# A change to a kernel

A Trainium2 kernel in raw Bass. Each change is traced through the code before it is run; then its result is given, and at the end why.

## The inputs

From the reference program:

~~~python
kernel_name = 'mk_gnn_resnorm_d4_gnn_r16_52db4a'
~~~

The reference program's inputs, by name, type and shape:

~~~text
x: float32 [6250, 64]
src: int32 [200000]
dst: int32 [200000]
edge_attr_32: float32 [200000, 32]
edge_weight: float32 [200000]
L0_gnn_W1: float32 [64, 256]
L0_gnn_al1: float32 [4, 64]
L0_gnn_ar1: float32 [4, 64]
L0_gnn_b1: float32 [4, 64]
L0_gnn_W2: float32 [64, 256]
L0_gnn_al2: float32 [4, 64]
L0_gnn_ar2: float32 [4, 64]
L0_gnn_b2: float32 [4, 64]
L1_gnn_W0: float32 [64, 64]
L1_gnn_b0: float32 [64]
L1_gnn_W1: float32 [64, 64]
L1_gnn_b1: float32 [64]
L1_gnn_W2: float32 [64, 64]
L1_gnn_b2: float32 [64]
L1_gnn_Wf: float32 [256, 64]
L1_gnn_bf: float32 [64]
L3_gnn_W1: float32 [64, 64]
L3_gnn_b1: float32 [64]
L3_gnn_We1: float32 [32, 64]
L3_gnn_be1: float32 [64]
L3_gnn_bias1: float32 [64]
L3_gnn_W2: float32 [64, 64]
L3_gnn_b2: float32 [64]
L3_gnn_We2: float32 [32, 64]
L3_gnn_be2: float32 [64]
L3_gnn_bias2: float32 [64]
L3_gnn_g1: float32 [64]
L3_gnn_beta1: float32 [64]
L3_gnn_g2: float32 [64]
L3_gnn_beta2: float32 [64]
~~~

## The kernel

This version passes the check below. Parts that the changes do not touch are left out, as marked.

~~~python
import numpy as np
import concourse.bass as bass
from concourse import mybir
from contextlib import ExitStack
F32 = mybir.dt.float32
I32 = mybir.dt.int32
F16 = mybir.dt.float16
BF16 = mybir.dt.bfloat16
ALU = mybir.AluOpType
ACT = mybir.ActivationFunctionType
AX = mybir.AxisListType
N = 6250
E = 200000
F = 64
H = 4
ED = 32
P = 128
EC = 1568
EP = P * EC
WN = 10
WG = 5
NG = 5
GN = WN * WG
BN = GN * NG
NT = BN // 2
T = N // NT
B = N // BN
NW = N // WN
NGR = N // GN
CH = 3
CAP = CH * P
WH = H * WN
TW = 3
KEY = 510
KPN = KEY // WN
REC = 5
XC = F + 1 + H
EF = ED + 2
EC3 = CH * EF
AGG = F + 1
QC = 1 + 2 * F
GS = 3
OHS = 5
KILO = 1024
TH = T // 2
NSL = 3
UNIT = 6
LOW = 2048.0
TQ = -(-WG * WH // 32)
EWS = 512.0
XTOP = 14
BK = 16
BLK = P * BK
NBLK = EP // BLK
RING = 3
LEAD = 6
HEAD = 16
STEPS = 8
BQ = 32
PER_BLOCK = STEPS * NGR // NBLK
BIG = 1.0e30
RND = 12582912.0
LN_EPS = 1e-05
BN_EPS = 1e-05
def build(nc, a):
    ctx = ExitStack()
    with ctx:
        def dram(name, shape, dt=F32):
            return nc.dram_tensor(name, shape, dt, kind="Internal").ap()
        def sem(name):
            return ctx.enter_context(nc.semaphore(name))
# ... lines 72 to 85 left out
        SB = 53000
        arena = ctx.enter_context(nc.sbuf_tensor("arena", [P, SB], F32))
# ... lines 88 to 97 left out
        def new(parts, *dims):
            off = top[0]
            top[0] += (int(np.prod(dims)) + 7) // 8 * 8
            return at(off, parts, *dims)
        x_sb = new(NT, T, F)
        dinv = new(NT, T)
# ... lines 104 to 109 left out
        ews = new(P, 4)
# ... lines 111 to 215 left out
        scl = new(P, 6, 2)
        xmax = new(P, 4)
        xd = new(NT, 2, 2, F)
        xd_hl = new(NT, 2, 2 * F).bitcast(F16).rearrange("p b (t f) -> p b t f", f=2 * F)
        aggs = new(2 * F, BN)
        assert top[0] - small_off >= NW
        wcc = new(2 * F, 3, F)
        wconv = new(2 * F, 3, F)
        wf = new(F, 4, F)
        we = new(EC3, QC)
        bconv = new(NT, 12, F)
        bsum = new(EF, 2, 2 * F)
        yc = new(NT, 2, F)
        yT = new(F, 2, BN)
        stat = new(NT, 8, F)
        colm = new(NT, 4, T)
        segb = new(EC3, BN)
        top[0] = max(top[0], fixed)
        hout = new(NT, T, F)
        per_node = new(NT, T, QC)
        xin_off = top[0]
        xin = new(NT, T, F)
# ... lines 238 to 241 left out
        sq = new(NT, T, F)
        x_one = new(NT, T, F).bitcast(F16)
        slot_off = [top[0] + i * (NG * T * GN // 2 + 6) for i in range(2)]
        top[0] += 2 * (NG * T * GN // 2 + 6)
        def weight_slot(off):
            return at(off, P, NG * T * GN // 2).bitcast(F16).rearrange("p (g l t n) -> p g l t n", g=NG, l=2, n=GN)
        def count_slot(off):
            return at(off, P, NG * T * GN // 2).bitcast(F16).rearrange("p (g t n) -> p g t n", g=NG, n=GN)
# ... lines 250 to 253 left out
        bank = [ctx.enter_context(nc.psum_tensor(f"bank{i}", [P, 512], F32)) for i in range(8)]
        def bc(ap, axis, n):
            v = ap.unsqueeze(axis)
            shape = list(v.shape)
            shape[axis] = n
            return v.to_broadcast(shape)
        S = {}
        def s(name):
            if name not in S:
                S[name] = sem(name)
            return S[name]
# ... lines 265 to 291 left out
        def edge_rows(dram_ap, off):
            return dram_ap[bass.ds(off, CAP), :].rearrange("(p c) f -> p (c f)", c=CH)
        def nodes(dram_ap):
            return dram_ap.rearrange("(t p) f -> p t f", p=NT)
        def flat(ap):
            k = len(ap.shape) - 1
            if k == 1:
                return ap
            names = "abcde"[:k]
            return ap.rearrange(f"p {' '.join(names)} -> p ({' '.join(names)})")
        def wait_reg(eng, semaphore, value):
            eng.wait_ge(semaphore, value)
            eng.sem_inc(s(f"passed_{'sp' if eng is nc.sync else 'pool'}"), 1)
# ... lines 305 to 317 left out
        def batches(eng):
            for i in rounds(eng, B // UNIT):
                for u in range(UNIT):
                    yield i, u
            yield B // UNIT, 0
        def pieces(n):
            return 2 * B if n < 3 else B
        def kept(n):
            return n in (1, 2, 4, 5)
        def way(n):
            return -1 if n % 3 == 1 else 1
# ... lines 329 to 334 left out
        def slot_uses(n, i, piece):
# ... lines 336 to 338 left out
            return slot, uses, uses + (1 - sum(1 for m in range(n + 1) if kept(m)))
        def halves(n):
            return (0, 1) if way(n) > 0 else (1, 0)
        def block_of(n, i, u):
            return i * UNIT + u if way(n) > 0 else i * -UNIT + (B - 1 - u)
        def first(b):
            return isinstance(b, int) and b == 0
        PREP = {name: i + 1 for i, name in enumerate(("wgat_cleared", "v_made", "ptr_rows_wanted", "ew_max", "ew_top", "rec_made", "ptr_made", "items_made", "pace_made"))}
        def prep_sync(sp):
            sp.dma_start(heads.bitcast(I32), a["dst_heads"].to_broadcast([NT, EC])).then_inc(s("heads_loaded"), 16)
            sp.dma_start(xT_sb, a["xT"]).then_inc(s("xT_loaded"), 16)
            sp.dma_start(src_idx, a["src"]).then_inc(s("edges_loaded"), 16)
# ... lines 351 to 439 left out
        NG_PAR = ((NG + 1) // 2, NG // 2)
        ADJ = (tuple(range(0, NG, 2)), tuple(range(1, NG, 2)))
        ADJ_BASE = (0, B * len(ADJ[0]))
# ... lines 443 to 480 left out
        LOADS = 16 * WG
        ROWS = 16 * (WG + 1)
        AHEAD = 1
# ... lines 484 to 540 left out
        def conv_weights_sync(sp):
# ... lines 542 to 548 left out
            sp.dma_start(wf, a["L1_gnn_Wf"].rearrange("(i k) f -> k i f", k=F)).then_inc(q, 16)
            for i, n in enumerate(("L1_gnn_b0", "L1_gnn_b1", "L1_gnn_b2", "L1_gnn_bf", "L3_gnn_b1", "L3_gnn_b2", "L3_gnn_bias1", "L3_gnn_bias2",
                                   "L3_gnn_g1", "L3_gnn_beta1", "L3_gnn_g2", "L3_gnn_beta2")):
                sp.dma_start(bconv[:, i, :], a[n].unsqueeze(0).to_broadcast([NT, F])).then_inc(q, 16)
            for i in range(2):
                sp.dma_start(we[0:ED, 1 + i * F:1 + (i + 1) * F], a[f"L3_gnn_We{i + 1}"]).then_inc(q, 16)
                sp.dma_start(bsum[ED:ED + 1, 0, i * F:(i + 1) * F], a[f"L3_gnn_b{i + 1}"].unsqueeze(0)).then_inc(q, 16)
                sp.dma_start(bsum[ED:ED + 1, 1, i * F:(i + 1) * F], a[f"L3_gnn_be{i + 1}"].unsqueeze(0)).then_inc(q, 16)
        CONV_W = 16 * (6 + 4 + 1 + 12 + 6)
        def extra_sync(sp, n):
            count = sp.value_load(n_items, min_val=0, max_val=NW)
            with sp.If(count > 0):
                sp.wait_ge(s("cv_done"), n + 1)
                with sp.Fori(0, B) as b:
                    sp.dma_start(c_slots[0], adj_k_d[bass.ds(b * NG, NG), :, :, :].rearrange("g p t n -> p g t n")).then_inc(s("ex_loaded"), 16)
                    wait_reg(sp, s("ex_psum"), b + ((n - 3) * B + 1))
                if kept(n):
                    again = [block_of(n, 0, j) for j in range(NSL) if slot_of(n, j) == 0][0]
                    sp.dma_start(c_slots[0], adj_c_d[again * NG:(again + 1) * NG, :, :, :].rearrange("g p t n -> p g t n")).then_inc(s("ex_again"), 16)
        def conv_sync(sp, n):
            for i, u in batches(sp):
                b = block_of(n, i, u)
                for at_, half in enumerate(halves(n) if n < 3 else (0,)):
                    piece = u * (2 if n < 3 else 1) + at_
                    if kept(n) and first(i) and piece < NSL:
                        continue
                    slot, uses, loads = slot_uses(n, i, piece)
                    if not (isinstance(uses, int) and uses == 0):
                        wait_reg(sp, cv_used[slot], uses)
                    if n < 3:
                        if n == 0 and slot == 2 and first(i):
                            sp.wait_ge(s("pn_copied"), B)
                        for g in range(NG):
                            sp.dma_start(flat(w_slots[slot][:, g]), adj_w_d[bass.ds(b * NG + g, 1), :, half, :, :, :].rearrange("g p l t n -> p (g l t n)")).then_inc(cv_loaded[slot], 16)
                    else:
                        if n == 3 and slot == 2 and first(i):
                            sp.wait_ge(s("low_free"), 1)
                        for g in range(NG):
                            sp.dma_start(flat(c_slots[slot][:, g]), adj_c_d[bass.ds(b * NG + g, 1), :, :, :].rearrange("g p t n -> p (g t n)")).then_inc(cv_loaded[slot], 16)
        @block.sync
        def _(sp):
            logit_weights_sync(sp)
            prep_sync(sp)
            gat_weights_sync(sp, 0)
            win_sync(sp, 0)
            win_overflow_sync(sp, 0)
            gat_sync(sp, 0)
            gat_weights_sync(sp, 1)
            table_sync(sp, 1)
            win_sync(sp, 1)
            adj_overflow_sync(sp)
            win_overflow_sync(sp, 1)
            gat_sync(sp, 1)
            sp.wait_ge(s("gat_done"), 2)
            for n in range(6):
                if n >= 3:
                    extra_sync(sp, n)
                conv_sync(sp, n)
            sp.wait_ge(s("cv_done"), 7)
            sp.dma_start(nodes(a["out"]), x_sb).then_inc(s("out_stored"), 16)
            sp.wait_ge(s("out_stored"), 16)
        def consts_pool(pool):
            g = nc.gpsimd
            g.iota(iota_wn, [[1, WN]], base=0, channel_multiplier=0, allow_small_or_imprecise_dtypes=True)
            g.iota(iota_key, [[1, T * WN]], base=0, channel_multiplier=0, allow_small_or_imprecise_dtypes=True)
            g.iota(iota_lo, [[1, P]], base=0, channel_multiplier=0, allow_small_or_imprecise_dtypes=True)
            g.iota(win_node, [[WN, NW]], base=0, channel_multiplier=0, allow_small_or_imprecise_dtypes=True)
            g.memset(ones, 1.0)
            g.memset(ident, 0.0).then_inc(s("pool_const"), 1)
            pool.wait_ge(s("pool_const"), 1)
            g.affine_select(out=ident, in_=ident, compare_op=ALU.not_equal, fill=1.0, base=0, pattern=[[-1, P]], channel_multiplier=1).then_inc(s("consts_made"), 1)
            g.iota(thr, [[WN * NT, 5]], base=0, channel_multiplier=WN, allow_small_or_imprecise_dtypes=True)
            g.iota(kid, [[NT, 5]], base=0, channel_multiplier=1, allow_small_or_imprecise_dtypes=True)
            g.iota(iota_nw, [[1, NW]], base=0, channel_multiplier=0, allow_small_or_imprecise_dtypes=True)
            g.memset(onesw, 1.0).then_inc(s("consts_made"), 1)
            pool.wait_ge(s("prep_step"), PREP["ptr_rows_wanted"])
            for c in range(5):
                g.indirect_dma_start(rowd[:, c, :], None, a["dst"], bass.IndirectOffsetOnAxis(ap=rowi[:, c:c + 1], axis=0)).then_inc(s("ptr_rows_here"), 16)
# ... lines 627 to 668 left out
        def _(pool):
            consts_pool(pool)
            pool.wait_ge(s("prep_step"), PREP["rec_made"])
            for layer in range(2):
                blocks_pool(pool, layer)
        v = nc.vector
        def power_of_two(d, out, value):
            v.tensor_scalar(out.bitcast(I32), value.bitcast(I32), 0x7F800000, None, ALU.bitwise_and)
            d.drain()
        def over_power(out, power, log):
            v.tensor_scalar(out.bitcast(I32), power.bitcast(I32), -1.0, float((log + 254) << 23), ALU.mult, ALU.add)
# ... lines 680 to 849 left out
        def logits(d, par, rows, er, nw, step=0):
# ... lines 851 to 1046 left out
            def logits_parts(n, t0):
                d.wait_ge(s("gat_v"), n + 1)
                e = bank[5][0:NT, 0:4 * H].rearrange("p (t k) -> p t k", k=2 * H)
                v.tensor_copy(xt[:, bass.ds(t0, 2), F + 1:XC], e[:, :, 0:H])
                v.tensor_copy(er_sb[:, bass.ds(t0, 2), :], e[:, :, H:2 * H])
                d.drain().then_inc(s("gat_xt"), 1)
# ... lines 1053 to 1070 left out
                logits_parts(B - 2, 2 * B - 4)
                logits_parts(B - 1, 2 * B - 2)
        ln_count = [0]
        def layer_norm(d):
            ln_count[0] += 1
            v.tensor_reduce(colm[:, 0, :], x_sb, AX.X, ALU.add)
            d.drain()
            v.tensor_scalar(colm[:, 0, :], colm[:, 0, :], 1.0 / F, None, ALU.mult)
            d.drain()
            v.tensor_tensor(x_sb, x_sb, bc(colm[:, 0, :], 2, F), ALU.subtract)
            d.drain()
            v.tensor_tensor(sq, x_sb, x_sb, ALU.mult)
            d.drain()
            v.tensor_reduce(colm[:, 1, :], sq, AX.X, ALU.add)
            d.drain()
            v.tensor_scalar(colm[:, 1, :], colm[:, 1, :], 1.0 / F, LN_EPS, ALU.mult, ALU.add)
            d.drain().then_inc(s("ln_var"), 1)
            d.wait_ge(s("ln_std"), ln_count[0])
            v.reciprocal(colm[:, 3, :], colm[:, 2, :])
            d.drain()
            v.tensor_tensor(x_sb, x_sb, bc(colm[:, 3, :], 2, F), ALU.mult)
            d.drain()
        def per_node_weights_vector(d):
            d.wait_ge(s("conv_w"), CONV_W)
            v.memset(we[0:ED, 0:1], 0.0)
            v.memset(we[ED:EF, :], 0.0)
            d.drain()
            v.tensor_copy(we[ED:EF, 0:1], ident[ED:EF, EF - 1:EF])
            v.tensor_tensor(we[ED:ED + 1, 1:QC], bsum[ED:ED + 1, 0, :], bsum[ED:ED + 1, 1, :], ALU.add)
            d.drain().then_inc(s("we_made"), 1)
        def degrees_vector(d):
            d.wait_ge(s("pn_evac"), B)
            v.tensor_scalar(colm[:, 3, :], per_node[:, :, 0], 1.0, None, ALU.add)
            d.drain()
            v.tensor_scalar(colm[:, 0, :], colm[:, 3, :], 0.0, None, ALU.is_gt)
            v.tensor_scalar(colm[:, 1, :], colm[:, 3, :], 1e-30, None, ALU.max)
            d.drain().then_inc(s("ln_var"), 1)
            ln_count[0] += 1
            d.wait_ge(s("ln_std"), ln_count[0])
            v.reciprocal(colm[:, 3, :], colm[:, 2, :])
            d.drain()
            v.tensor_tensor(dinv, colm[:, 3, :], colm[:, 0, :], ALU.mult)
            d.drain()
        def top_scale(d, n, x_in):
            if n in (1, 2):
                v.tensor_reduce(xmax[0:NT, 0:1], colm[:, 0, 0:B], AX.X, ALU.max)
            else:
                v.scalar_tensor_tensor(sq, x_in, -1.0, x_in, ALU.mult, ALU.max)
                d.drain()
                v.tensor_reduce(xmax[0:NT, 0:1], flat(sq), AX.X, ALU.max)
            d.drain().then_inc(s("top_x"), 1)
            k = n + 2 if n < 3 else 5
            d.wait_ge(s("top_xt"), k)
            v.tensor_reduce(xmax[0:1, 1:2], bank[6][0:1, 0:NT], AX.X, ALU.max)
            d.drain()
            v.tensor_scalar(xmax[0:1, 1:2], xmax[0:1, 1:2], 1e-30, None, ALU.max)
            d.drain().then_inc(s("top_x"), 1)
            d.wait_ge(s("top_xb"), k)
            v.tensor_copy(xmax[:, 2:3], bank[6][:, 256:257])
            d.drain()
            power_of_two(d, xmax[:, 3:4], xmax[:, 2:3])
            over_power(scl[:, n, 0:1], xmax[:, 3:4], XTOP)
            if n < 3:
                v.tensor_scalar(scl[:, n, 1:2], xmax[:, 3:4], 2.0 ** -XTOP, ews[:, 2:3], ALU.mult, ALU.mult)
            else:
                v.tensor_scalar(scl[:, n, 1:2], xmax[:, 3:4], 2.0 ** -XTOP, None, ALU.mult)
            d.drain()
        def parts_vector(d, n, x_in):
            top_scale(d, n, x_in)
            up = scl[0:NT, n, 0:1]
            for h in halves(n):
                t = slice(h * TH, (h + 1) * TH)
                v.tensor_scalar(x_one[:, t, 0:F], x_in[:, t, :], up, None, ALU.mult)
                d.drain()
                v.scalar_tensor_tensor(x_one[:, t, F:2 * F], x_in[:, t, :], up, x_one[:, t, 0:F], ALU.mult, ALU.subtract)
                d.drain().then_inc(s("x_hl"), 1)
        def ones_of(n):
            return x_alt if n == 3 else x_one
        LN_BLOCKS = 2
        def layer_norm_block(d, b, n, into):
            t2 = bass.ds(b * 2, 2)
            rows = x_sb[:, t2, :]
            count = LN_BLOCKS + (n - 2) * B
            v.tensor_reduce(colm[:, 0, t2], rows, AX.X, ALU.add)
            d.drain()
            v.tensor_scalar(colm[:, 0, t2], colm[:, 0, t2], 1.0 / F, None, ALU.mult)
            d.drain()
            v.tensor_tensor(rows, rows, bc(colm[:, 0, t2], 2, F), ALU.subtract)
            d.drain()
            v.tensor_tensor(yc, rows, rows, ALU.mult)
            d.drain()
            v.tensor_reduce(colm[:, 1, t2], yc, AX.X, ALU.add)
            d.drain()
            v.tensor_scalar(colm[:, 1, t2], colm[:, 1, t2], 1.0 / F, LN_EPS, ALU.mult, ALU.add)
            d.drain().then_inc(s("ln_var"), 1)
            d.wait_ge(s("ln_std"), b + (count + 1))
            v.reciprocal(colm[:, 3, t2], colm[:, 2, t2])
            d.drain()
            v.tensor_tensor(rows, rows, bc(colm[:, 3, t2], 2, F), ALU.mult)
            d.drain()
            v.tensor_scalar(into[:, t2, 0:F], rows, 4096.0, None, ALU.mult)
            d.drain()
            v.scalar_tensor_tensor(into[:, t2, F:2 * F], rows, 4096.0, into[:, t2, 0:F], ALU.mult, ALU.subtract)
            d.drain()
        def extra_vector(d, n):
            count = d.value_load(n_items, min_val=0, max_val=NW)
            with d.If(count > 0):
                with d.Fori(0, B) as b:
                    k = b + (n - 3) * B
                    d.wait_ge(s("ex_psum"), k + 1)
                    v.tensor_scalar(extra[:, bass.ds(b * BN, BN)], bank[6][:, 0:BN], scl[:, n, 1:2], float(KILO), ALU.mult, ALU.mult).then_inc(s("ex_done"), 1)
                d.drain()
        def conv_vector(d, n, x_in, x_out):
            def add_final(b, k):
                t2 = bass.ds(b * 2, 2)
                d.wait_ge(s("cv_f"), k + 1)
                f = bank[5][0:NT, 0:2 * F].rearrange("p (t f) -> p t f", f=F)
                if n == 0:
                    v.tensor_copy(facc[:, t2, :], f)
                else:
                    v.tensor_tensor(facc[:, t2, :], facc[:, t2, :], f, ALU.add)
                d.drain()
                if n == 2:
                    v.tensor_tensor(x_sb[:, t2, :], x_sb[:, t2, :], facc[:, t2, :], ALU.add)
                    d.drain()
                    v.tensor_tensor(x_sb[:, t2, :], x_sb[:, t2, :], bc(bconv[:, 3, :], 1, 2), ALU.add)
                    d.drain()
                    layer_norm_block(d, b, 2, ones_of(3))
            def post(b, par, k):
                t2 = bass.ds(b * 2, 2)
                if n >= 3:
                    d.wait_ge(s("cv_psum"), k + 1)
                    d.wait_ge(s("cv_y"), k)
                    v.scalar_tensor_tensor(aggs, bank[par][:, 0:BN], scl[:, n, 1:2], extra[:, bass.ds(b * BN, BN)], ALU.mult, ALU.add)
                    d.drain().then_inc(s("cv_aggc"), 1)
                d.wait_ge(s("cv_y"), k + 1)
                y = bank[2][0:NT, 0:2 * F].rearrange("p (t f) -> p t f", f=F)
                if n < 3:
                    dv = bc(dinv[:, t2], 2, F)
                    v.tensor_tensor(yc, y, dv, ALU.mult)
                    d.drain()
                    v.tensor_tensor(yc, yc, bc(bconv[:, n, :], 1, 2), ALU.add)
                    d.drain()
                    v.tensor_scalar(flat(yc), flat(yc), 0.0, None, ALU.max)
                    d.drain().then_inc(s("cv_ev"), 1)
                    if n < 2:
                        v.tensor_tensor(x_out[:, t2, :], yc, dv, ALU.mult)
                        d.drain()
                        v.tensor_reduce(colm[:, 0, bass.ds(b, 1)], x_out[:, t2, :].rearrange("p t f -> p (t f)"), AX.X, ALU.max)
                elif n == 3:
                    v.tensor_copy(x_out[:, t2, :], y)
                    d.drain().then_inc(s("cv_ev"), 1)
                    layer_norm_block(d, b, 3, ones_of(4))
                else:
                    l = n - 4
                    v.tensor_tensor(yc, y, per_node[:, t2, 1 + l * F:1 + (l + 1) * F], ALU.add)
                    d.drain().then_inc(s("cv_ev"), 1)
                    v.tensor_tensor(yc, yc, bc(bconv[:, 4 + l, :], 1, 2), ALU.add)
                    d.drain()
                    v.tensor_scalar(flat(yc), flat(yc), 0.0, None, ALU.max)
                    d.drain()
                    v.tensor_tensor(x_out[:, t2, :], yc, bc(bconv[:, 6 + l, :], 1, 2), ALU.add)
                    d.drain()
                    v.tensor_reduce(stat[:, 5, :], x_out[:, t2, :].rearrange("p t f -> p f t"), AX.X, ALU.add)
                    d.drain()
                    v.tensor_tensor(stat[:, 0, :], stat[:, 0, :], stat[:, 5, :], ALU.add)
                    d.drain()
            for i, u in batches(d):
                k = i * UNIT + (u + n * B)
# ... lines 1240 to 1243 left out
                d.drain().then_inc(s("cv_self"), 1)
                if not (first(i) and u == 0):
                    former = block_of(n, i, u) - way(n)
                    post(former, 1 - u % 2, k - 1)
                    if n < 3:
                        add_final(former, k - 1)
            if n in (2, 3):
                d.drain().then_inc(s("x_hl"), 1)
            last = block_of(n, B // UNIT, 0)
            post(last, 0, n * B + B - 1)
            if n < 3:
                add_final(last, n * B + B - 1)
            if n in (2, 3):
                d.drain().then_inc(s("x_hl"), 1)
        def batch_norm(d, z, l):
            d.drain().then_inc(s("bn_sum"), 1)
            d.wait_ge(s("bn_mean"), 2 * l + 1)
            v.tensor_scalar(stat[:, 1, :], bank[6][0:NT, 0:F], 1.0 / N, None, ALU.mult)
            d.drain()
            v.tensor_tensor(z, z, bc(stat[:, 1, :], 1, T), ALU.subtract)
            d.drain()
            v.tensor_tensor(sq, z, z, ALU.mult)
            d.drain()
            v.tensor_reduce(stat[:, 0, :], sq.rearrange("p t f -> p f t"), AX.X, ALU.add)
            d.drain().then_inc(s("bn_sum"), 1)
            d.wait_ge(s("bn_mean"), 2 * l + 2)
            v.tensor_scalar(stat[:, 2, :], bank[6][0:NT, 0:F], 1.0 / N, BN_EPS, ALU.mult, ALU.add)
            d.drain().then_inc(s("bn_var"), 1)
            d.wait_ge(s("bn_std"), l + 1)
            v.reciprocal(stat[:, 4, :], stat[:, 3, :])
            d.drain()
            v.tensor_tensor(stat[:, 4, :], stat[:, 4, :], bconv[:, 8 + 2 * l, :], ALU.mult)
            d.drain()
            v.tensor_tensor(z, z, bc(stat[:, 4, :], 1, T), ALU.mult)
            d.drain()
            v.tensor_tensor(z, z, bc(bconv[:, 9 + 2 * l, :], 1, T), ALU.add)
            d.drain()
        @block.vector
        def _(d):
# ... lines 1283 to 1301 left out
            gat_vector(d, 1)
            d.drain().then_inc(s("gat_done"), 1)
            degrees_vector(d)
            layer_norm(d)
            v.tensor_tensor(xin, x_sb, bc(dinv, 2, F), ALU.mult)
            d.drain()
            v.tensor_scalar(own_w[:, 0:NT], ident[0:NT, 0:NT], ews[0:NT, 1:2], None, ALU.mult)
            v.tensor_copy(own_c[:, 0:NT], ident[0:NT, 0:NT])
            v.tensor_copy(wcc[0:F, 0, :], ident[0:F, 0:F])
            v.tensor_copy(wcc[F:2 * F, 0, :], ident[F:2 * F, F:2 * F])
            for n in (3, 4):
                v.memset(scl[:, n, 0:1], 4096.0)
                v.memset(scl[:, n, 1:2], 1.0 / 4096.0)
            parts_vector(d, 0, xin)
            d.drain().then_inc(s("cv_done"), 1)
            conv_vector(d, 0, xin, hout)
            parts_vector(d, 1, hout)
            d.drain().then_inc(s("cv_done"), 1)
            conv_vector(d, 1, hout, xin)
            parts_vector(d, 2, xin)
            d.drain().then_inc(s("cv_done"), 1)
            conv_vector(d, 2, xin, None)
            d.sem_inc(s("low_free"), 1)
            v.memset(extra, 0.0)
            d.drain().then_inc(s("cv_done"), 1)
            extra_vector(d, 3)
            conv_vector(d, 3, None, x_sb)
            ln_count[0] += 2 * B
            v.memset(stat[:, 0, :], 0.0)
            d.drain().then_inc(s("cv_done"), 1)
            extra_vector(d, 4)
            conv_vector(d, 4, None, hout)
            batch_norm(d, hout, 0)
            parts_vector(d, 5, hout)
            d.drain().then_inc(s("cv_done"), 1)
            extra_vector(d, 5)
            v.memset(stat[:, 0, :], 0.0)
            d.drain()
            conv_vector(d, 5, hout, xin)
            batch_norm(d, xin, 1)
            v.tensor_tensor(x_sb, x_sb, xin, ALU.add)
            d.drain()
            layer_norm(d)
            d.drain().then_inc(s("cv_done"), 1)
        mm = nc.tensor.matmul
        def prep_tensor(pe):
            pe.wait_ge(s("consts_made"), 1)
            pe.wait_ge(s("prep_step"), PREP["ew_max"])
            mm(bank[6][0:1, 0:P], lhsT=ews[:, 3:4], rhs=ident, start=True, stop=True).then_inc(s("top_xt"), 1)
            pe.wait_ge(s("prep_step"), PREP["ew_top"])
            mm(bank[6][:, 256:257], lhsT=ones[0:1, :], rhs=ews[0:1, 2:3], start=True, stop=True).then_inc(s("top_xb"), 1)
            pe.wait_ge(s("xT_loaded"), 16)
            pe.wait_ge(s("prep_step"), PREP["v_made"])
            for t in range(T):
                last = mm(bank[7][0:NT, t * 2 * H:(t + 1) * 2 * H], lhsT=xT_sb[:, t * NT:(t + 1) * NT], rhs=vw[:, 0, :], start=True, stop=True)
            last.then_inc(s("el_psum"), 1)
# ... lines 1358 to 1441 left out
            def logits_parts(n):
                pe.wait_ge(s("gat_hTc"), n + 1)
                wait_some(pe, s("gat_xt"), n)
                for half in range(2):
                    last = mm(bank[5][0:NT, half * 2 * H:(half + 1) * 2 * H], lhsT=hT[:, half * NT:(half + 1) * NT], rhs=vw[:, 1, :], start=True, stop=True)
                last.then_inc(s("gat_v"), 1)
# ... lines 1448 to 1481 left out
        def by_group(out):
            return out.rearrange("p (g n) -> p g n", n=GN)
        def weighted_mms(out, n, slot, half, t):
            first_, tile = half == halves(n)[0] and t == 0, half * TH + t
            mm(by_group(out), lhsT=x_one[:, tile, :], rhs=w_slots[slot][0:NT, :, 0, t, :], start=first_, stop=False)
            return mm(by_group(out), lhsT=x_two[:, tile, :], rhs=w_slots[slot][0:NT, :, 1, t, :], start=False, stop=False)
        def count_mms(out, n, slot, t, stop=False):
            return mm(by_group(out), lhsT=ones_of(n)[:, t, :], rhs=c_slots[slot][0:NT, :, t, :], start=t == 0, stop=stop)
        def top_scale_tensor(pe, n):
            if n in (3, 4):
                return
            k = n if n < 3 else 3
            pe.wait_ge(s("top_x"), 2 * k + 1)
            mm(bank[6][0:1, 0:NT], lhsT=xmax[0:NT, 0:1], rhs=ident[0:NT, 0:NT], start=True, stop=True).then_inc(s("top_xt"), 1)
            pe.wait_ge(s("top_x"), 2 * k + 2)
            mm(bank[6][:, 256:257], lhsT=ones[0:1, :], rhs=xmax[0:1, 1:2], start=True, stop=True).then_inc(s("top_xb"), 1)
        def extra_tensor(pe, n):
            count = pe.value_load(n_items, min_val=0, max_val=NW)
            with pe.If(count > 0):
                pe.wait_ge(s("cv_done"), n + 1)
                with pe.Fori(0, B) as b:
                    k = b + (n - 3) * B
# ... lines 1504 to 1583 left out
        def _(pe):
            prep_tensor(pe)
            pe.wait_ge(s("table_made"), 1)
            for layer in range(2):
                win_tensor(pe, layer)
                if layer == 1:
                    adj_overflow_tensor(pe)
                win_overflow_tensor(pe, layer)
                gat_tensor(pe, layer)
            for n in range(6):
                top_scale_tensor(pe, n)
                if n >= 3:
                    extra_tensor(pe, n)
                conv_tensor(pe, n)
                if n >= 4:
                    batch_norm_tensor(pe, n - 4)
        act_ = nc.scalar.activation
# ... lines 1601 to 1676 left out
        def gat_scalar(act):
            def transposed(n):
                act.wait_ge(s("gat_hT"), n + 1)
                act_(hT, bank[4][0:F, 0:BN], ACT.Copy, scale=1.0 / H).then_inc(s("gat_hTc"), 1)
            for i in rounds(act, B // NG):
                for u in range(NG):
                    n = i * NG + u
                    act.wait_ge(s("gat_y"), n + 1)
                    act_(flat(yt[:, u]), flat(yv[:, u]), ACT.Tanh).then_inc(s("gat_tanh"), 1)
                    if not (first(i) and u < 1):
                        transposed(n - 1)
            transposed(B - 1)
        std_count = [0]
        def std_scalar(act):
            std_count[0] += 1
            act.wait_ge(s("ln_var"), std_count[0])
            act_(colm[:, 2, :], colm[:, 1, :], ACT.Sqrt).then_inc(s("ln_std"), 1)
        def per_node_scalar(act):
            act.wait_ge(s("we_made"), 1)
            for c in range(1, CH):
                act.dma_start(we[c * EF:(c + 1) * EF, :], we[0:EF, :]).then_inc(s("we_here"), 16)
            for b in rounds(act, B):
                act.wait_ge(s("pn_psum"), b)
                act_(segb, seg_t[:, bass.ds(b * BN, BN)], ACT.Copy).then_inc(s("pn_copied"), 1)
        def std_block(act, b, n):
            t2 = bass.ds(b * 2, 2)
# ... lines 1703 to 1709 left out
        def conv_scalar(act, n):
            def sums(par, k):
                act.wait_ge(s("cv_psum"), k + 1)
                act.wait_ge(s("cv_y"), k)
                act_(aggs, bank[par][:, 0:BN], ACT.Copy, scale=scl[:, n, 1:2]).then_inc(s("cv_aggc"), 1)
            for at_, h in enumerate(halves(n)):
                act.wait_ge(s("x_hl"), 2 * n + at_ + 1)
                t = slice(h * TH, (h + 1) * TH)
                act_(x_two[:, t, :], x_one[:, t, :], ACT.Copy, scale=1.0 / LOW).then_inc(s("x_low"), 1)
            def transposed(k):
                act.wait_ge(s("cv_yT"), k + 1)
                act.wait_ge(s("cv_f"), k)
                for i in range(2 if n == 0 else 1):
                    last = act_(yT[:, i, :], bank[3 + i][0:F, 0:BN], ACT.Copy)
                last.then_inc(s("cv_yTc"), 1)
            for i, u in batches(act):
                k = i * UNIT + u + n * B
                if not (first(i) and u == 0):
                    sums(1 - u % 2, k - 1)
                    transposed(k - 1)
                    if n == 2:
                        std_block(act, i * UNIT + u - 1, n)
            sums(0, n * B + B - 1)
            transposed(n * B + B - 1)
            if n == 2:
                std_block(act, B - 1, n)
        @block.scalar
        def _(act):
            act.wait_ge(s("el_psum"), 1)
            for layer in range(2):
                act.wait_ge(s("table_made"), layer + 1)
                act.dma_start(nodes(er_d), er_sb).then_inc(s("er_stored"), 16)
                win_scalar(act, layer)
                if layer == 1:
                    adj_overflow_scalar(act)
                win_overflow_scalar(act, layer)
                if layer == 0:
                    gat_scalar(act)
                else:
                    per_node_scalar(act)
            std_scalar(act)
            std_scalar(act)
            for n in range(6):
                if n < 3:
                    conv_scalar(act, n)
                if n == 3:
                    identity_conv_scalar(act, n)
                    std_count[0] += 2 * B
                if n >= 4:
                    act.wait_ge(s("bn_var"), n - 3)
                    act_(stat[:, 3, :], stat[:, 2, :], ACT.Sqrt).then_inc(s("bn_std"), 1)
            std_scalar(act)
_OUT = ((N, F), "float32")
def kernel(**inputs):
    import concourse.bacc as bacc
    from concourse.bass_utils import run_bass_kernel_spmd as run
    nc = bacc.Bacc("TRN2", target_bir_lowering=False, num_devices=1)
    g = {k: np.ascontiguousarray(v) for k, v in inputs.items()}
    pad = EP - E
    src = np.concatenate([g.pop("src"), np.zeros(pad, np.int32)])
    dst = np.concatenate([g.pop("dst"), np.full(pad, N + 22, np.int32)])
    ew = g.pop("edge_weight")
    ea = g.pop("edge_attr_32")
    feats = np.zeros((EP, EF), np.float32)
    feats[:E, 0:ED] = ea
    feats[:E, ED] = 1.0
    feats[:E, ED + 1] = ew
    def blocks(v):
        return np.ascontiguousarray(v.reshape(NBLK, P, BK).transpose(1, 0, 2)).reshape(P, EC)
    g["src"] = blocks(src)
    g["dst_blocks"] = blocks(dst)
    g["dst"] = dst.reshape(EC, P)
    g["dst_heads"] = np.ascontiguousarray(dst.reshape(EC, P)[:, 0]).reshape(1, EC)
    g["edge_weight"] = blocks(np.concatenate([ew, np.zeros(pad, np.float32)]))
    g["edge_features"] = feats
    g["xT"] = np.ascontiguousarray(g["x"].T)
    arrays, aps = {}, {}
    for k, v in g.items():
        arrays[f"in_{k}"] = v
        aps[k] = nc.dram_tensor(f"in_{k}", v.shape, mybir.dt.from_np(v.dtype), kind="ExternalInput").ap()
    aps["out"] = nc.dram_tensor("out_0", _OUT[0], F32, kind="ExternalOutput").ap()
    build(nc, aps)
    r = run(nc, [arrays], core_ids=[0])
    return r.results[0]["out_0"]
~~~

## The check

Each version is built for the chip and then run in the instruction-level simulator with its race detector on. The run must end, and the outputs must be finite and agree with the reference within bounds. A version can fail by a data race, a semaphore race, a deadlock, NaN or inf, wrong values, a read of memory that it has not written, or a refusal by the build. The simulator fills memory that was never written with NaN and refuses most reads of bytes that still belong to an earlier tile. The race detector takes semaphore waits and drains, with what follows from them, as order. Queue order serves between TensorE's matmuls and transposes, except in the row-tile case below; on another engine it does not order a compute instruction's write after an earlier compute instruction's read, whatever the distance. It also counts as data races, when nothing orders them, two engines on one PSUM bank and 32-partition quadrant, reads included; two matmuls from different row tiles of one tiling mode into one bank and quadrant; and two Pool instructions in which different Q7 cores both read or both write the same 16 partitions, the cores being counted from each operand's start partition. A wait on an engine's compute instruction covers its earlier compute instructions. Most reads of SBUF or PSUM bytes last written under another tensor's name are refused, padding included.

## Change 1, to the kernel above

~~~diff
--- before.py
+++ after.py
@@ -1,3 +1,4 @@
+import math
 import numpy as np
 import concourse.bass as bass
 from concourse import mybir
@@ -223,9 +224,10 @@
         wconv = new(2 * F, 3, F)
         wf = new(F, 4, F)
         we = new(EC3, QC)
-        bconv = new(NT, 12, F)
+        bconv = new(P, 12, F)
         bsum = new(EF, 2, 2 * F)
         yc = new(NT, 2, F)
+        yd = new(NT, 3, F)
         yT = new(F, 2, BN)
         stat = new(NT, 8, F)
         colm = new(NT, 4, T)
@@ -339,6 +341,8 @@
             return slot, uses, uses + (1 - sum(1 for m in range(n + 1) if kept(m)))
         def halves(n):
             return (0, 1) if way(n) > 0 else (1, 0)
+        def half(h):
+            return slice(h * TH, (h + 1) * TH)
         def block_of(n, i, u):
             return i * UNIT + u if way(n) > 0 else i * -UNIT + (B - 1 - u)
         def first(b):
@@ -549,7 +553,7 @@
             sp.dma_start(wf, a["L1_gnn_Wf"].rearrange("(i k) f -> k i f", k=F)).then_inc(q, 16)
             for i, n in enumerate(("L1_gnn_b0", "L1_gnn_b1", "L1_gnn_b2", "L1_gnn_bf", "L3_gnn_b1", "L3_gnn_b2", "L3_gnn_bias1", "L3_gnn_bias2",
                                    "L3_gnn_g1", "L3_gnn_beta1", "L3_gnn_g2", "L3_gnn_beta2")):
-                sp.dma_start(bconv[:, i, :], a[n].unsqueeze(0).to_broadcast([NT, F])).then_inc(q, 16)
+                sp.dma_start(bconv[:, i, :], a[n].unsqueeze(0).to_broadcast([P, F])).then_inc(q, 16)
             for i in range(2):
                 sp.dma_start(we[0:ED, 1 + i * F:1 + (i + 1) * F], a[f"L3_gnn_We{i + 1}"]).then_inc(q, 16)
                 sp.dma_start(bsum[ED:ED + 1, 0, i * F:(i + 1) * F], a[f"L3_gnn_b{i + 1}"].unsqueeze(0)).then_inc(q, 16)
@@ -604,9 +608,10 @@
                 if n >= 3:
                     extra_sync(sp, n)
                 conv_sync(sp, n)
-            sp.wait_ge(s("cv_done"), 7)
-            sp.dma_start(nodes(a["out"]), x_sb).then_inc(s("out_stored"), 16)
-            sp.wait_ge(s("out_stored"), 16)
+            for h in range(2):
+                sp.wait_ge(s("cv_done"), 7 + h)
+                sp.dma_start(nodes(a["out"])[:, half(h), :], x_sb[:, half(h), :]).then_inc(s("out_stored"), 16)
+            sp.wait_ge(s("out_stored"), 32)
         def consts_pool(pool):
             g = nc.gpsimd
             g.iota(iota_wn, [[1, WN]], base=0, channel_multiplier=0, allow_small_or_imprecise_dtypes=True)
@@ -1071,24 +1076,25 @@
                 logits_parts(B - 2, 2 * B - 4)
                 logits_parts(B - 1, 2 * B - 2)
         ln_count = [0]
-        def layer_norm(d):
+        def layer_norm(d, t):
             ln_count[0] += 1
-            v.tensor_reduce(colm[:, 0, :], x_sb, AX.X, ALU.add)
-            d.drain()
-            v.tensor_scalar(colm[:, 0, :], colm[:, 0, :], 1.0 / F, None, ALU.mult)
-            d.drain()
-            v.tensor_tensor(x_sb, x_sb, bc(colm[:, 0, :], 2, F), ALU.subtract)
-            d.drain()
-            v.tensor_tensor(sq, x_sb, x_sb, ALU.mult)
-            d.drain()
-            v.tensor_reduce(colm[:, 1, :], sq, AX.X, ALU.add)
-            d.drain()
-            v.tensor_scalar(colm[:, 1, :], colm[:, 1, :], 1.0 / F, LN_EPS, ALU.mult, ALU.add)
+            rows = x_sb[:, t, :]
+            v.tensor_reduce(colm[:, 0, t], rows, AX.X, ALU.add)
+            d.drain()
+            v.tensor_scalar(colm[:, 0, t], colm[:, 0, t], 1.0 / F, None, ALU.mult)
+            d.drain()
+            v.tensor_tensor(rows, rows, bc(colm[:, 0, t], 2, F), ALU.subtract)
+            d.drain()
+            v.tensor_tensor(sq[:, t, :], rows, rows, ALU.mult)
+            d.drain()
+            v.tensor_reduce(colm[:, 1, t], sq[:, t, :], AX.X, ALU.add)
+            d.drain()
+            v.tensor_scalar(colm[:, 1, t], colm[:, 1, t], 1.0 / F, LN_EPS, ALU.mult, ALU.add)
             d.drain().then_inc(s("ln_var"), 1)
             d.wait_ge(s("ln_std"), ln_count[0])
-            v.reciprocal(colm[:, 3, :], colm[:, 2, :])
-            d.drain()
-            v.tensor_tensor(x_sb, x_sb, bc(colm[:, 3, :], 2, F), ALU.mult)
+            v.reciprocal(colm[:, 3, t], colm[:, 2, t])
+            d.drain()
+            v.tensor_tensor(rows, rows, bc(colm[:, 3, t], 2, F), ALU.mult)
             d.drain()
         def per_node_weights_vector(d):
             d.wait_ge(s("conv_w"), CONV_W)
@@ -1098,6 +1104,20 @@
             v.tensor_copy(we[ED:EF, 0:1], ident[ED:EF, EF - 1:EF])
             v.tensor_tensor(we[ED:ED + 1, 1:QC], bsum[ED:ED + 1, 0, :], bsum[ED:ED + 1, 1, :], ALU.add)
             d.drain().then_inc(s("we_made"), 1)
+            for i in range(2):
+                v.scalar_tensor_tensor(aggs[:, i * F:(i + 1) * F], bconv[:, 8 + i, :], -1.0, bconv[:, 8 + i, :], ALU.mult, ALU.max)
+            d.drain()
+            for i in range(2):
+                v.tensor_reduce(xmax[:, i:i + 1], aggs[:, i * F:(i + 1) * F], AX.X, ALU.max)
+            d.drain()
+            v.scalar_tensor_tensor(xmax[:, 2:3], xmax[:, 0:1], float(math.ceil(math.sqrt(N))), xmax[:, 1:2], ALU.mult, ALU.add)
+            d.drain()
+            v.tensor_scalar(xmax[:, 2:3], xmax[:, 2:3], 1e-30, None, ALU.max)
+            d.drain()
+            power_of_two(d, xmax[:, 3:4], xmax[:, 2:3])
+            over_power(scl[:, 5, 0:1], xmax[:, 3:4], XTOP)
+            v.tensor_scalar(scl[:, 5, 1:2], xmax[:, 3:4], 2.0 ** -XTOP, None, ALU.mult)
+            d.drain()
         def degrees_vector(d):
             d.wait_ge(s("pn_evac"), B)
             v.tensor_scalar(colm[:, 3, :], per_node[:, :, 0], 1.0, None, ALU.add)
@@ -1111,15 +1131,15 @@
             d.drain()
             v.tensor_tensor(dinv, colm[:, 3, :], colm[:, 0, :], ALU.mult)
             d.drain()
-        def top_scale(d, n, x_in):
-            if n in (1, 2):
+        def top_scale(d, n):
+            if n == 0:
+                v.tensor_reduce(xmax[0:NT, 0:1], dinv, AX.X, ALU.max)
+                d.drain()
+                v.tensor_scalar(xmax[0:NT, 0:1], xmax[0:NT, 0:1], math.sqrt(F), None, ALU.mult)
+            else:
                 v.tensor_reduce(xmax[0:NT, 0:1], colm[:, 0, 0:B], AX.X, ALU.max)
-            else:
-                v.scalar_tensor_tensor(sq, x_in, -1.0, x_in, ALU.mult, ALU.max)
-                d.drain()
-                v.tensor_reduce(xmax[0:NT, 0:1], flat(sq), AX.X, ALU.max)
             d.drain().then_inc(s("top_x"), 1)
-            k = n + 2 if n < 3 else 5
+            k = n + 2
             d.wait_ge(s("top_xt"), k)
             v.tensor_reduce(xmax[0:1, 1:2], bank[6][0:1, 0:NT], AX.X, ALU.max)
             d.drain()
@@ -1130,23 +1150,21 @@
             d.drain()
             power_of_two(d, xmax[:, 3:4], xmax[:, 2:3])
             over_power(scl[:, n, 0:1], xmax[:, 3:4], XTOP)
-            if n < 3:
-                v.tensor_scalar(scl[:, n, 1:2], xmax[:, 3:4], 2.0 ** -XTOP, ews[:, 2:3], ALU.mult, ALU.mult)
-            else:
-                v.tensor_scalar(scl[:, n, 1:2], xmax[:, 3:4], 2.0 ** -XTOP, None, ALU.mult)
-            d.drain()
+            v.tensor_scalar(scl[:, n, 1:2], xmax[:, 3:4], 2.0 ** -XTOP, ews[:, 2:3], ALU.mult, ALU.mult)
+            d.drain()
+        def parts_half(d, n, x_in, t):
+            up = scl[0:NT, n, 0:1]
+            v.tensor_scalar(x_one[:, t, 0:F], x_in[:, t, :], up, None, ALU.mult)
+            d.drain()
+            v.scalar_tensor_tensor(x_one[:, t, F:2 * F], x_in[:, t, :], up, x_one[:, t, 0:F], ALU.mult, ALU.subtract)
+            d.drain().then_inc(s("x_hl"), 1)
         def parts_vector(d, n, x_in):
-            top_scale(d, n, x_in)
-            up = scl[0:NT, n, 0:1]
+            top_scale(d, n)
             for h in halves(n):
-                t = slice(h * TH, (h + 1) * TH)
-                v.tensor_scalar(x_one[:, t, 0:F], x_in[:, t, :], up, None, ALU.mult)
-                d.drain()
-                v.scalar_tensor_tensor(x_one[:, t, F:2 * F], x_in[:, t, :], up, x_one[:, t, 0:F], ALU.mult, ALU.subtract)
-                d.drain().then_inc(s("x_hl"), 1)
+                parts_half(d, n, x_in, half(h))
         def ones_of(n):
             return x_alt if n == 3 else x_one
-        LN_BLOCKS = 2
+        LN_BLOCKS = 3
         def layer_norm_block(d, b, n, into):
             t2 = bass.ds(b * 2, 2)
             rows = x_sb[:, t2, :]
@@ -1193,10 +1211,10 @@
                 if n == 2:
                     v.tensor_tensor(x_sb[:, t2, :], x_sb[:, t2, :], facc[:, t2, :], ALU.add)
                     d.drain()
-                    v.tensor_tensor(x_sb[:, t2, :], x_sb[:, t2, :], bc(bconv[:, 3, :], 1, 2), ALU.add)
+                    v.tensor_tensor(x_sb[:, t2, :], x_sb[:, t2, :], bc(bconv[0:NT, 3, :], 1, 2), ALU.add)
                     d.drain()
                     layer_norm_block(d, b, 2, ones_of(3))
-            def post(b, par, k):
+            def post(b, par, k, foremost=False):
                 t2 = bass.ds(b * 2, 2)
                 if n >= 3:
                     d.wait_ge(s("cv_psum"), k + 1)
@@ -1209,7 +1227,7 @@
                     dv = bc(dinv[:, t2], 2, F)
                     v.tensor_tensor(yc, y, dv, ALU.mult)
                     d.drain()
-                    v.tensor_tensor(yc, yc, bc(bconv[:, n, :], 1, 2), ALU.add)
+                    v.tensor_tensor(yc, yc, bc(bconv[0:NT, n, :], 1, 2), ALU.add)
                     d.drain()
                     v.tensor_scalar(flat(yc), flat(yc), 0.0, None, ALU.max)
                     d.drain().then_inc(s("cv_ev"), 1)
@@ -1225,15 +1243,26 @@
                     l = n - 4
                     v.tensor_tensor(yc, y, per_node[:, t2, 1 + l * F:1 + (l + 1) * F], ALU.add)
                     d.drain().then_inc(s("cv_ev"), 1)
-                    v.tensor_tensor(yc, yc, bc(bconv[:, 4 + l, :], 1, 2), ALU.add)
+                    v.tensor_tensor(yc, yc, bc(bconv[0:NT, 4 + l, :], 1, 2), ALU.add)
                     d.drain()
                     v.tensor_scalar(flat(yc), flat(yc), 0.0, None, ALU.max)
                     d.drain()
-                    v.tensor_tensor(x_out[:, t2, :], yc, bc(bconv[:, 6 + l, :], 1, 2), ALU.add)
-                    d.drain()
-                    v.tensor_reduce(stat[:, 5, :], x_out[:, t2, :].rearrange("p t f -> p f t"), AX.X, ALU.add)
-                    d.drain()
-                    v.tensor_tensor(stat[:, 0, :], stat[:, 0, :], stat[:, 5, :], ALU.add)
+                    v.tensor_tensor(x_out[:, t2, :], yc, bc(bconv[0:NT, 6 + l, :], 1, 2), ALU.add)
+                    d.drain()
+                    if foremost:
+                        v.tensor_tensor(stat[:, 6, :], x_out[:, t2, :][:, 0, :], x_out[:, t2, :][:, 1, :], ALU.add)
+                        d.drain()
+                        v.tensor_scalar(stat[:, 6, :], stat[:, 6, :], 0.5, None, ALU.mult)
+                        d.drain()
+                    v.tensor_tensor(yc, x_out[:, t2, :], bc(stat[:, 6, :], 1, 2), ALU.subtract)
+                    d.drain()
+                    v.tensor_tensor(yd[:, 0:2, :], yc, yc, ALU.mult)
+                    v.tensor_tensor(yd[:, 2, :], yc[:, 0, :], yc[:, 1, :], ALU.add)
+                    d.drain()
+                    v.tensor_tensor(yd[:, 0, :], yd[:, 0, :], yd[:, 1, :], ALU.add)
+                    v.tensor_tensor(stat[:, 7, :], stat[:, 7, :], yd[:, 2, :], ALU.add)
+                    d.drain()
+                    v.tensor_tensor(stat[:, 5, :], stat[:, 5, :], yd[:, 0, :], ALU.add)
                     d.drain()
             for i, u in batches(d):
                 k = i * UNIT + (u + n * B)
@@ -1244,7 +1273,7 @@
                 d.drain().then_inc(s("cv_self"), 1)
                 if not (first(i) and u == 0):
                     former = block_of(n, i, u) - way(n)
-                    post(former, 1 - u % 2, k - 1)
+                    post(former, 1 - u % 2, k - 1, first(i) and u == 1)
                     if n < 3:
                         add_final(former, k - 1)
             if n in (2, 3):
@@ -1255,16 +1284,23 @@
                 add_final(last, n * B + B - 1)
             if n in (2, 3):
                 d.drain().then_inc(s("x_hl"), 1)
-        def batch_norm(d, z, l):
+        def clear_sums(d):
+            v.memset(stat[:, 5, :], 0.0)
+            v.memset(stat[:, 7, :], 0.0)
+        def batch_norm_factors(d, l):
+            v.scalar_tensor_tensor(stat[:, 0, :], stat[:, 6, :], float(T), stat[:, 7, :], ALU.mult, ALU.add)
+            v.tensor_scalar(stat[:, 7, :], stat[:, 7, :], 2.0, None, ALU.mult)
             d.drain().then_inc(s("bn_sum"), 1)
             d.wait_ge(s("bn_mean"), 2 * l + 1)
             v.tensor_scalar(stat[:, 1, :], bank[6][0:NT, 0:F], 1.0 / N, None, ALU.mult)
             d.drain()
-            v.tensor_tensor(z, z, bc(stat[:, 1, :], 1, T), ALU.subtract)
-            d.drain()
-            v.tensor_tensor(sq, z, z, ALU.mult)
-            d.drain()
-            v.tensor_reduce(stat[:, 0, :], sq.rearrange("p t f -> p f t"), AX.X, ALU.add)
+            v.tensor_tensor(stat[:, 6, :], stat[:, 6, :], stat[:, 1, :], ALU.subtract)
+            d.drain()
+            v.scalar_tensor_tensor(stat[:, 7, :], stat[:, 6, :], float(T), stat[:, 7, :], ALU.mult, ALU.add)
+            d.drain()
+            v.tensor_tensor(stat[:, 7, :], stat[:, 7, :], stat[:, 6, :], ALU.mult)
+            d.drain()
+            v.tensor_tensor(stat[:, 0, :], stat[:, 5, :], stat[:, 7, :], ALU.add)
             d.drain().then_inc(s("bn_sum"), 1)
             d.wait_ge(s("bn_mean"), 2 * l + 2)
             v.tensor_scalar(stat[:, 2, :], bank[6][0:NT, 0:F], 1.0 / N, BN_EPS, ALU.mult, ALU.add)
@@ -1272,11 +1308,16 @@
             d.wait_ge(s("bn_std"), l + 1)
             v.reciprocal(stat[:, 4, :], stat[:, 3, :])
             d.drain()
-            v.tensor_tensor(stat[:, 4, :], stat[:, 4, :], bconv[:, 8 + 2 * l, :], ALU.mult)
-            d.drain()
-            v.tensor_tensor(z, z, bc(stat[:, 4, :], 1, T), ALU.mult)
-            d.drain()
-            v.tensor_tensor(z, z, bc(bconv[:, 9 + 2 * l, :], 1, T), ALU.add)
+            v.tensor_tensor(stat[:, 4, :], stat[:, 4, :], bconv[0:NT, 8 + 2 * l, :], ALU.mult)
+            d.drain()
+            v.tensor_tensor(stat[:, 1, :], stat[:, 1, :], stat[:, 4, :], ALU.mult)
+            d.drain()
+            v.tensor_tensor(stat[:, 1, :], bconv[0:NT, 9 + 2 * l, :], stat[:, 1, :], ALU.subtract)
+            d.drain()
+        def batch_norm_half(d, z, t):
+            v.tensor_tensor(z[:, t, :], z[:, t, :], bc(stat[:, 4, :], 1, TH), ALU.mult)
+            d.drain()
+            v.tensor_tensor(z[:, t, :], z[:, t, :], bc(stat[:, 1, :], 1, TH), ALU.add)
             d.drain()
         @block.vector
         def _(d):
@@ -1302,9 +1343,13 @@
             gat_vector(d, 1)
             d.drain().then_inc(s("gat_done"), 1)
             degrees_vector(d)
-            layer_norm(d)
-            v.tensor_tensor(xin, x_sb, bc(dinv, 2, F), ALU.mult)
-            d.drain()
+            top_scale(d, 0)
+            for h in halves(0):
+                t = half(h)
+                layer_norm(d, t)
+                v.tensor_tensor(xin[:, t, :], x_sb[:, t, :], bc(dinv[:, t], 2, F), ALU.mult)
+                d.drain()
+                parts_half(d, 0, xin, t)
             v.tensor_scalar(own_w[:, 0:NT], ident[0:NT, 0:NT], ews[0:NT, 1:2], None, ALU.mult)
             v.tensor_copy(own_c[:, 0:NT], ident[0:NT, 0:NT])
             v.tensor_copy(wcc[0:F, 0, :], ident[0:F, 0:F])
@@ -1312,7 +1357,6 @@
             for n in (3, 4):
                 v.memset(scl[:, n, 0:1], 4096.0)
                 v.memset(scl[:, n, 1:2], 1.0 / 4096.0)
-            parts_vector(d, 0, xin)
             d.drain().then_inc(s("cv_done"), 1)
             conv_vector(d, 0, xin, hout)
             parts_vector(d, 1, hout)
@@ -1327,22 +1371,27 @@
             extra_vector(d, 3)
             conv_vector(d, 3, None, x_sb)
             ln_count[0] += 2 * B
-            v.memset(stat[:, 0, :], 0.0)
+            clear_sums(d)
             d.drain().then_inc(s("cv_done"), 1)
             extra_vector(d, 4)
             conv_vector(d, 4, None, hout)
-            batch_norm(d, hout, 0)
-            parts_vector(d, 5, hout)
+            batch_norm_factors(d, 0)
+            for h in halves(5):
+                batch_norm_half(d, hout, half(h))
+                parts_half(d, 5, hout, half(h))
             d.drain().then_inc(s("cv_done"), 1)
             extra_vector(d, 5)
-            v.memset(stat[:, 0, :], 0.0)
+            clear_sums(d)
             d.drain()
             conv_vector(d, 5, hout, xin)
-            batch_norm(d, xin, 1)
-            v.tensor_tensor(x_sb, x_sb, xin, ALU.add)
-            d.drain()
-            layer_norm(d)
-            d.drain().then_inc(s("cv_done"), 1)
+            batch_norm_factors(d, 1)
+            for h in range(2):
+                t = half(h)
+                batch_norm_half(d, xin, t)
+                v.tensor_tensor(x_sb[:, t, :], x_sb[:, t, :], xin[:, t, :], ALU.add)
+                d.drain()
+                layer_norm(d, t)
+                d.sem_inc(s("cv_done"), 1)
         mm = nc.tensor.matmul
         def prep_tensor(pe):
             pe.wait_ge(s("consts_made"), 1)
@@ -1488,9 +1537,9 @@
         def count_mms(out, n, slot, t, stop=False):
             return mm(by_group(out), lhsT=ones_of(n)[:, t, :], rhs=c_slots[slot][0:NT, :, t, :], start=t == 0, stop=stop)
         def top_scale_tensor(pe, n):
-            if n in (3, 4):
+            if n >= 3:
                 return
-            k = n if n < 3 else 3
+            k = n
             pe.wait_ge(s("top_x"), 2 * k + 1)
             mm(bank[6][0:1, 0:NT], lhsT=xmax[0:NT, 0:1], rhs=ident[0:NT, 0:NT], start=True, stop=True).then_inc(s("top_xt"), 1)
             pe.wait_ge(s("top_x"), 2 * k + 2)
@@ -1687,10 +1736,10 @@
                         transposed(n - 1)
             transposed(B - 1)
         std_count = [0]
-        def std_scalar(act):
+        def std_scalar(act, t):
             std_count[0] += 1
             act.wait_ge(s("ln_var"), std_count[0])
-            act_(colm[:, 2, :], colm[:, 1, :], ACT.Sqrt).then_inc(s("ln_std"), 1)
+            act_(colm[:, 2, t], colm[:, 1, t], ACT.Sqrt).then_inc(s("ln_std"), 1)
         def per_node_scalar(act):
             act.wait_ge(s("we_made"), 1)
             for c in range(1, CH):
@@ -1716,6 +1765,8 @@
                 act.wait_ge(s("x_hl"), 2 * n + at_ + 1)
                 t = slice(h * TH, (h + 1) * TH)
                 act_(x_two[:, t, :], x_one[:, t, :], ACT.Copy, scale=1.0 / LOW).then_inc(s("x_low"), 1)
+                if n == 0 and at_ == 0:
+                    std_scalar(act, half(halves(0)[1]))
             def transposed(k):
                 act.wait_ge(s("cv_yT"), k + 1)
                 act.wait_ge(s("cv_f"), k)
@@ -1747,8 +1798,8 @@
                     gat_scalar(act)
                 else:
                     per_node_scalar(act)
-            std_scalar(act)
-            std_scalar(act)
+            std_scalar(act, slice(0, T))
+            std_scalar(act, half(halves(0)[0]))
             for n in range(6):
                 if n < 3:
                     conv_scalar(act, n)
@@ -1758,7 +1809,8 @@
                 if n >= 4:
                     act.wait_ge(s("bn_var"), n - 3)
                     act_(stat[:, 3, :], stat[:, 2, :], ACT.Sqrt).then_inc(s("bn_std"), 1)
-            std_scalar(act)
+            for h in range(2):
+                std_scalar(act, half(h))
 _OUT = ((N, F), "float32")
 def kernel(**inputs):
     import concourse.bacc as bacc
~~~

### Trace

1. Hunks in order, no judgement.
 - `import math`; `bconv` goes from 125 to 128 partitions and its DMAs widen to match; new `yd = new(NT, 3, F)`, 192 floats or 768 bytes per partition.
 - `half(h)` helper: slices 0:25 and 25:50.
 - Output is stored in two DMAs on `cv_done` 7 and 8, ending at `out_stored` 32.
 - `layer_norm(d, t)` works on a slice of `x_sb`, `sq`, `colm`.
 - `per_node_weights_vector` gains a bound for conv 5 in `aggs`, `xmax`, `scl[:, 5]`.
 - `top_scale` uses `dinv` for n = 0 and is gone for n = 5; `parts_half` is split out; `LN_BLOCKS` becomes 3.
 - `post` gains `foremost` and keeps shifted sums in `stat[:, 5]`, `[:, 6]`, `[:, 7]`.
 - `batch_norm` splits into `batch_norm_factors` and `batch_norm_half`; the main Vector stream is reordered by halves.
 - TensorE drops top scale 3; ScalarE calls `std_scalar` per slice.

2. `bconv` on 128 partitions. Twelve DMAs still add 12*16, so `CONV_W` is unchanged. Slices with the 125-partition buffers become `bconv[0:NT, ...]`. The reads at full height are only `bconv[:, 8 + i, :]` into `aggs`, which has 2*F = 128 partitions, and the DMA writes all 128 first. The operands start in partition 0. This closes. The total arena use cannot be formed, since allocations are left out.

3. Conv 5 bound. Indices 8 and 9 of the list are `L3_gnn_g1` and `L3_gnn_beta1`, so the bound is max|g|*80 + max|beta|, with ceil(sqrt(6250)) = 80. A normalised column entry cannot exceed sqrt(N - 1). The scale leaves the data well inside fp16 range, with a hi and a lo part. Each write-then-read there has a `d.drain()`, and `power_of_two` holds its own. Does anything else use `aggs`, `xmax` or `scl` at that time? The printed users come after `gat_done`; the call site and the buffer overlaying `small_off` are left out, so nothing is claimed there.

4. Semaphores of the norm. Degrees: `ln_var` 1, `ln_std` 1. Half 0: `ln_var` 2, ScalarE `std_scalar(act, half(halves(0)[0]))` gives `ln_std` 2. `parts_half` raises `x_hl` to 1. ScalarE then copies `x_two` half 0 and calls `std_scalar` for half 1, waiting on `ln_var` 3, which Vector raises without needing anything more from ScalarE. Then `x_hl` 2. No cycle. `LN_BLOCKS = 3` matches three earlier roots; the body of `std_block` is left out. After the 2*B = 50 block norms both counters stand at 53, and the final halves use 54 and 55 on both engines.

5. `top_scale` counts. Prep gives `top_xt` 1; n = 0, 1, 2 wait for 2, 3, 4, and `top_scale_tensor` waits `top_x` 1 to 6. Both sides drop n = 5. `dinv` is drained before the first read. The bound `dinv`*8 covers `x_sb`*`dinv`, since a normalised row of 64 cannot exceed sqrt(63).

6. Half-wise layer norm and `sq`. ScalarE may write `x_two` half 0 while Vector writes `sq[:, 25:50]`. The place of `x_two` is left out, so only the disjoint slices of `sq` and `x_sb` are certain. `colm[:, 2, t]` is rewritten by ScalarE after `ln_var`, which Vector raises after draining its earlier reciprocal.

7. Output. After half 0, `layer_norm` ends with `d.drain()`, then `d.sem_inc(s("cv_done"), 1)` gives 7; the drain stands before the increment. The DMA reads `x_sb[:, 0:25]`, while Vector touches 25:50. Both DMAs together reach 32, the only wait on that semaphore. Closed.

8. Shifted sums in `post`. `foremost` holds for i = 0, u = 1, the first `post` of conv 4 and of conv 5, so `stat[:, 6]` is written before it is read. `clear_sums` zeroes 5 and 7, and a drain follows. `yd[:, 0:2]` and `yd[:, 2]` both only read `yc`; a drain; then `yd[:, 0]` and `stat[:, 7]` are written to disjoint rows; a drain; `stat[:, 5]`; a drain. The next trip's write of `yc` comes after these drains.

9. Variance algebra. With d = shift - mean, the sum of squares is S5 + d*(T*d + 2*S7). The code doubles `stat[:, 7]`, adds T*d, multiplies by d, adds `stat[:, 5]`. The mean sum is T*shift + S7, using S7 before doubling. Values agree if executed in order.

10. Is the old `stat[:, 7]` safe while it is doubled? The lines are:
 `v.scalar_tensor_tensor(stat[:, 0, :], stat[:, 6, :], float(T), stat[:, 7, :], ALU.mult, ALU.add)`
 `v.tensor_scalar(stat[:, 7, :], stat[:, 7, :], 2.0, None, ALU.mult)`
 `d.drain().then_inc(s("bn_sum"), 1)`
 The first reads `stat[:, 7]` on 125 partitions, 64 floats. The second writes exactly those bytes. Both are Vector instructions, and no wait or drain lies between them; the drain comes after both. The check states that queue order off TensorE does not order a write after an earlier read. The last drain, at the end of `post`, is before both, so it cannot order them against each other.

11. Could something in between give order? The pair is adjacent, with no semaphore. The second instruction's reading its own output in place is harmless, but the read by its predecessor is a separate access. Other added pairs separate such accesses: for example in `post`, `stat[:, 6]` is drained before it is scaled. The pair runs for l = 0 and again for l = 1.

12. `batch_norm_half` and the rest of the factors have a drain after each step. `parts_half` for conv 5 writes `x_one` after `bn_mean`, which follows the TensorE reads of conv 4; `batch_norm_tensor` is left out. PSUM bank 6 is read only after `bn_mean`, as printed.

13. Ranking: the write of `stat[:, 7]` after the unordered read in step 10 is on every run and needs no special schedule. The left-out overlays offer only possibilities. The forecast is a data race on `stat[:, 7, :]` in `batch_norm_factors`, first with l = 0.

Verdict before the run: it fails with a data race (chance of passing: 7 in 100).

### Result

The version passed the check. It also gave the right result on a Trainium2 chip.

## Why change 1 passed

A near version failed with a data race:

~~~text
RaceCondition: Single-core race (core 0)
WRITE(arena) without proper synchronization with prior op READ(arena) which is DVE instruction #12841, but this WRITE is only synchronized with DVE instructions through #12840.
Prior Instruction I-13777 : DVE TensorTensor out=[dt.float32@arena_set+12976:[[53000, 125], [1, 128]]] in=[dt.float32@arena_set+12848:[[53000, 125], [1, 128]], dt.float32@arena_set+12848:[[53000, 125], [1, 128]]] op=AluOpType.mult 
Current Instruction I-13778 : DVE TensorTensor out=[dt.float32@arena_set+12848:[[53000, 125], [1, 64]]] in=[dt.float32@arena_set+12848:[[53000, 125], [1, 64]], dt.float32@arena_set+12912:[[53000, 125], [1, 64]]] op=AluOpType.add 
~~~

From that version to this one:

~~~diff
--- before.py
+++ after.py
@@ -228,5 +228,5 @@
         bsum = new(EF, 2, 2 * F)
         yc = new(NT, 2, F)
-        yd = new(NT, 2, F)
+        yd = new(NT, 3, F)
         yT = new(F, 2, BN)
         stat = new(NT, 8, F)
@@ -1257,9 +1257,9 @@
                     v.tensor_tensor(yc, x_out[:, t2, :], bc(stat[:, 6, :], 1, 2), ALU.subtract)
                     d.drain()
-                    v.tensor_tensor(yd, yc, yc, ALU.mult)
-                    v.tensor_tensor(yc[:, 0, :], yc[:, 0, :], yc[:, 1, :], ALU.add)
+                    v.tensor_tensor(yd[:, 0:2, :], yc, yc, ALU.mult)
+                    v.tensor_tensor(yd[:, 2, :], yc[:, 0, :], yc[:, 1, :], ALU.add)
                     d.drain()
                     v.tensor_tensor(yd[:, 0, :], yd[:, 0, :], yd[:, 1, :], ALU.add)
-                    v.tensor_tensor(stat[:, 7, :], stat[:, 7, :], yc[:, 0, :], ALU.add)
+                    v.tensor_tensor(stat[:, 7, :], stat[:, 7, :], yd[:, 2, :], ALU.add)
                     d.drain()
                     v.tensor_tensor(stat[:, 5, :], stat[:, 5, :], yd[:, 0, :], ALU.add)
~~~

The riskiest place is the new accumulation in `post`. The near version squared all of `yc` into `yd` and then, with no drain, wrote `yc[:, 0, :]`. The message names that pair: I-13777 reads 128 floats from +12848 with `mult`, and I-13778 writes 64 floats at +12848 with `add`. The write was synchronized only through #12840, while the read was #12841. The deciding rule comes from the check's text and this message: Vector queue order does not order a write after an earlier read.

In the passing version `v.tensor_tensor(yd[:, 2, :], yc[:, 0, :], yc[:, 1, :], ALU.add)` writes a third row, made by `yd = new(NT, 3, F)`. Both instructions then only read `yc` and write disjoint rows. The sum into `stat[:, 7, :]` reads `yd[:, 2, :]` after a drain, and further drains precede the next write of `yc`.

On the chip, the Trainium skill's PSUM page gives Vector's queue as strict FIFO, and its VectorE page warns about a same-engine read after a write. It does not show this write-after-read going wrong. No chip run of the near version is printed, so harm there is not shown.

The trace in hindsight. Step 10 went wrong. It called the in-place doubling of `stat[:, 7, :]` a certain race because its predecessor reads the same bytes with no drain between. The run did not flag it. The assumption was that the stated rule catches every such pair.

A visible difference is the footprint. The doubling reads and writes exactly the 64 floats of `stat[:, 7, :]` that its predecessor read. In the near version, the later instruction re-read and wrote pieces of a 128-float read. Likely the later identical read stands in for the earlier one in the detector, but no line or message confirms this. Step 11 dismissed that in-place read as harmless without asking this.

Step 11's comparison is also false: the drain before `stat[:, 6]` is scaled separates a write from a read, not a read from a write. Step 13 built the forecast on step 10, so it falls with it. Step 8 read the `yd` lines correctly and closes the near version's fault.

To carry over. When Vector sums are packed into shared scratch, check whether an undrained instruction overwrites part of what its predecessor reads, as `yc[:, 0, :]` was here. An identical in-place footprint passed once here, so do not call such a pair certain to fail.
